# A change to a kernel

A Trainium2 kernel in raw Bass. Each change is traced through the code before it is run; then its result is given, and at the end why.

## The inputs

From the reference program:

~~~python
kernel_name = 'mk_gnn_resnorm_d4_gnn_r8_40c523'
~~~

The reference program's inputs, by name, type and shape:

~~~text
x: float32 [6250, 96]
src: int32 [106250]
dst: int32 [106250]
edge_attr_96: float32 [106250, 96]
edge_weight: float32 [106250]
L0_gnn_Wq: float32 [96, 96]
L0_gnn_bq: float32 [96]
L0_gnn_Wk: float32 [96, 96]
L0_gnn_bk: float32 [96]
L0_gnn_We: float32 [96, 96]
L0_gnn_be: float32 [96]
L0_gnn_Wv: float32 [96, 96]
L0_gnn_bv: float32 [96]
L1_gnn_W_self1: float32 [96, 96]
L1_gnn_W_neigh1: float32 [96, 96]
L1_gnn_W_pool: float32 [96, 96]
L1_gnn_b_pool: float32 [96]
L1_gnn_W_self2: float32 [96, 96]
L1_gnn_W_neigh2: float32 [96, 96]
L1_gnn_g1: float32 [96]
L1_gnn_beta1: float32 [96]
L1_gnn_g2: float32 [96]
L1_gnn_beta2: float32 [96]
L2_gnn_weight: float32 [96, 96]
L2_gnn_bias: float32 [96]
L3_gnn_W: float32 [96, 96]
L3_gnn_bias: float32 [96]
L3_gnn_gamma: float32 [96]
L3_gnn_beta: float32 [96]
~~~

## The kernel

This version passes the check below. Parts that the changes do not touch are left out, as marked.

~~~python
from contextlib import ExitStack
import concourse.bass as bass
from concourse import mybir
P = 128
TQ = 4
QE = TQ * P
GQ = 4
GP = GQ // 2
CT = 4
CN = CT * P
HEADS = 8
RJ = 8
# ... lines 13 to 19 left out
I32 = mybir.dt.int32
AX_X = mybir.AxisListType.X
# ... lines 22 to 27 left out
def wait(eng, sem, value):
    if isinstance(value, int) and value <= 0:
        return
    if isinstance(sem, Signal):
        eng.wait_ge(sem.sem, value + sem.base)
    else:
        eng.wait_ge(sem, value)
def counts(done):
    return done.sem if isinstance(done, Signal) else done
class Signal:
    def __init__(self, sem, base):
        self.sem, self.base = sem, base
class Steps:
    def __init__(self, eng, sem, pin):
        self.eng, self.sem, self.n, self.pin = eng, sem, 0, pin
    def did(self, ins):
        ins.then_inc(self.sem, 1)
        self.n += 1
    def settle(self):
        self.eng.wait_ge(self.sem, self.n)
def gnn_kernel(nc, N, E, dims, a):
    F = dims["F"]
    NT, QT, ET = node_tiles(N), q_tiles(N), edge_tiles(E)
    NP, NPQ, EP = NT * P, QT * P, ET * P
    NQ, NG = ET // TQ, ET // TQ // GQ
    NC = -(-NT // CT)
    QC = -(-QT // CT)
# ... lines 55 to 57 left out
    KV, PAIR = 2 * F, 2 * F
    SC = F + HEADS
    AGG = SC + 1
    ACC = NP + QE
    KB = 8
    assert KB * CT * KV <= ACC
    assert RP <= P and F % 32 == 0 and AGG <= P
    def tiles_of(c, n=NT):
        return range(c * CT, min(n, (c + 1) * CT))
    def upper(c):
        return sum(len(tiles_of(m)) > 2 for m in range(c + 1))
    def valid(c):
        return min(N, (c + 1) * CN) - c * CN
    def ready(c):
        left = N - min(N, (c + 1) * CN)
# ... lines 73 to 78 stand in the diff
    with ctx:
        def sb(name, shape, dt=F32):
            return ctx.enter_context(nc.sbuf_tensor(name, shape, dt))
        def sem(name):
            return ctx.enter_context(nc.semaphore(name))
# ... lines 84 to 87 left out
        kv_table = dram("kv_table", (NP, KV))
        q_table = dram("q_table", (NPQ, F))
        pair_table = dram("pair_table", (NP, PAIR))
        ci_table = dram("ci_table", (NP, F))
        h_table = dram("h_table", (NP, F))
        rank_rows = dram("rank_rows", (NQ, QE), BF16)
        keep_rows = dram("keep_rows", (NQ, QE), BF16)
        deg_row = dram("deg_row", (NT, P))
        ident = sb("ident", [P, P])
        iota_s = sb("iota_s", [P, P])
        iota_col = sb("iota_col", [P, 1])
        ones = sb("ones", [P, P])
        x_nodes = sb("x_nodes", [P, NT, F])
# ... lines 101 to 104 left out
        starts = sb("starts", [1, ET], I32)
        offs = sb("offs", [1, ET], I32)
# ... lines 107 to 109 left out
        acc = sb("acc", [P, ACC])
        acc_max = sb("acc_max", [P, ACC])
        spare = sb("spare", [P, 2 * NP])
# ... lines 113 to 127 left out
        rows = sb("rows", [P, GQ, TQ, KV])
# ... lines 129 to 132 left out
        h_new = sb("h_new", [P, 2, CT, F])
        half = sb("half", [P, 2, CT, F])
        z_inv = sb("z_inv", [P, CT, HEADS])
        stats = sb("stats", [P, 2, CT, BN_DIM])
        moments = sb("moments", [P, 2, CT, 2])
        dev = sb("dev", [P, 2, CT])
        stats_2 = sb("stats_2", [P, 2, CT, BN_DIM])
        moments_2 = sb("moments_2", [P, 2, CT, 2])
        dev_2 = sb("dev_2", [P, 2, CT])
        eps = sb("eps", [P, 1])
        small = sb("small", [P, 2, 2, CT])
        r_all = sb("r_all", [P, NT])
        s_all = sb("s_all", [P, NT])
        degree = sb("degree", [P, 4, NT])
        deg_t = sb("deg_t", [NT, P])
        deg_in, r_deg, c_in, c_out = (degree[:, m, :] for m in range(4))
        bn_stat = sb("bn_stat", [F, 2, NC, BN_DIM])
# ... lines 150 to 152 left out
        at = 0
        def carve(words):
            nonlocal at
            at += words
            return first_only[:, at - words:at]
        attr = carve(GQ * QE)[0:F1].rearrange("f (k e) -> f k e", k=GQ)
        rank_row = carve(GQ * QE // 2).bitcast(BF16).rearrange("p (k e) -> p k e", k=GQ)
        q_win = carve(GQ * TQ * F).rearrange("p (k j w) -> p k j w", k=GQ, j=TQ)
        pick = carve(2 * QE).rearrange("p (k e) -> p k e", k=2)
        at = 0
        keep_row = carve(GQ * QE // 2)[0:F].bitcast(BF16).rearrange("f (k e) -> f k e", k=GQ)
        scanned = carve(2 * QE)[0:F].rearrange("f (k e) -> f k e", k=2)
        last = carve(2 * QE).rearrange("p (k j e) -> p k j e", k=2, j=TQ)
# ... lines 166 to 171 stand in the diff
        r_wide = spare[0:F, NP:2 * NP]
        xu = spare[:, 0:NT * 2 * F].rearrange("p (t w) -> p t w", t=NT)
        at = NP
        W = RJ * P
        prep = [spare[:, at + m * W:at + (m + 1) * W] for m in range(3)]
        assert at + 3 * W + ET + 2 * NQ <= 2 * NP
        QB = 4
        assert QB * CT * F <= 3 * W
        q_all = spare[:, at:at + QB * CT * F].rearrange("p (b t w) -> p b t w", b=QB, t=CT)
        edge_i = prep[0][0:RP].bitcast(I32)
        rank_b = prep[2][0:RP, 0:W // 2].bitcast(BF16)
        edge_2 = prep[0][0:RP].bitcast(I32)
        prev_i = prep[1][0:RP].bitcast(I32)
        keep_b = prep[2][0:RP, 0:W // 2].bitcast(BF16)
        first_b = spare[:, at + 3 * W:at + 3 * W + ET].bitcast(I32)
        quad_i = spare[:, at + 3 * W + ET:at + 3 * W + ET + 2 * NQ].bitcast(I32).rearrange("p (m q) -> p m q", m=2)
        kv_out = acc[:, 0:KB * CT * KV].rearrange("p (b t w) -> p b t w", b=KB, t=CT)
        x_two = acc_max[:, 0:2 * F].rearrange("p (k f) -> p k f", k=2)
        x_two_t = acc_max[0:F1, 2 * F:2 * F + 2 * P].rearrange("f (k e) -> f k e", k=2)
        x_plus = acc_max[:, 2 * F + 2 * P:4 * F + 2 * P].rearrange("p (k f) -> p k f", k=2)
        gathered = acc_max[:, 4 * F + 2 * P:4 * F + 2 * P + 2 * CT * F].rearrange("p (b t f) -> p b t f", b=2, t=CT)
        bank = [ctx.enter_context(nc.psum_tensor(f"bank{n}", [P, 512], F32)) for n in range(8)]
        iota = bank[7][:, 0:P]
        hist = bank[6][:, 0:NT]
# ... lines 196 to 199 left out
        def over(v, n):
            return v.rearrange("p (t o) -> p t o", o=1).to_broadcast([P, v.shape[-1], n])
        iota_over = iota.rearrange("p (o e) -> p o e", o=1).to_broadcast([P, TQ, P])
        iota_over_hi = bank[7][:, 0:NT].rearrange("p (o e) -> p o e", o=1).to_broadcast([P, TQ, NT])
# ... lines 204 to 208 left out
        s_kv, s_edges, s_first, s_cols, s_src, s_quads = (sem(f"s_{n}") for n in ("kv", "edges", "first", "cols", "src", "quads"))
# ... lines 210 to 217 left out
        rows_in = sems("rows_in", GQ)
        attr_in, rank_in, keep_in = sems("attr_in", GP), sems("rank_in", GP), sems("keep_in", GP)
        win_in = sems("win_in", GQ)
        pick_done, q_done = sem("pick_done"), sem("q_done")
        prod_step, prod_done, score_step, clip_done, exp_done, msg_done = (
            sem(n) for n in ("prod_step", "prod_done", "score_step", "clip_done", "exp_done", "msg_done"))
# ... lines 224 to 235 stand in the diff
        node_var, node_dev = sem("node_var"), sem("node_dev")
        a_var, c_var, d_var, e_var = (Signal(node_var, m * NC) for m in range(4))
        a_dev, c_dev, d_dev, e_dev = (Signal(node_dev, m * NC) for m in range(4))
        e_var_2, e_dev_2 = sem("e_var_2"), sem("e_dev_2")
# ... lines 240 to 247 left out
        c_leak, c_act, c_scale, c_table, c_outs = sem("c_leak"), sem("c_act"), sem("c_scale"), sem("c_table"), sems("c_outs", 2)
        u_x, u_turned, u_cols, u_mm, u_done = (sem(f"u_{n}") for n in ("x", "turned", "cols", "mm", "done"))
        d_mm, d_sum, d_scale, d_table, d_outs = sem("d_mm"), sem("d_sum"), sem("d_scale"), sem("d_table"), sems("d_outs", 2)
# ... lines 251 to 255 left out
        assert QC - QUERIES <= PREP - 8 and NC <= PREP - 2 and PREP % GQ == 0
# ... lines 257 to 259 left out
        def rolled(eng, body, parts):
            for lo, hi, _, kind in parts:
                for i in range(lo, hi):
                    body(i, kind)
        PLAIN = [(0, 1, False, True), (1, TAIL, True, True), (TAIL, NG, False, True)]
        FIRST = [(0, PREP // GQ, False, True), (PREP // GQ, TAIL, True, True), (TAIL, NG, False, True)]
        SIDE = NT // GQ
        WITH_SIDE = [(0, 1, False, True), (1, SIDE, True, True), (SIDE, SIDE + 1, False, True),
                     (SIDE + 1, TAIL, True, False), (TAIL, NG, False, False)]
        def side_tile(q, kind):
            return kind and (not isinstance(q, int) or q < NT)
# ... lines 271 to 284 left out
        def rows_of(t, c, lo, hi):
            n = len(tiles_of(c))
            return t.rearrange("(t p) w -> p t w", p=P)[:, c * CT:c * CT + n, lo:hi]
# ... lines 288 to 291 left out
        def load_attr(sp, g, h):
            sp.dma_start(attr[0:F, 2 * h:2 * h + 2, :], a["attr_cols"][:, bass.ds(g * (2 * QE), 2 * QE)]).then_inc(attr_in[h], 16)
        def load_rank(sp, g, h):
            sp.dma_start(rank_row[:, 2 * h:2 * h + 2, :], pair_row(rank_rows, g).to_broadcast([P, 2 * QE])).then_inc(rank_in[h], 16)
        def load_keep(sp, g, h):
            sp.dma_start(keep_row[:, 2 * h:2 * h + 2, :], pair_row(keep_rows, g).to_broadcast([F, 2 * QE])).then_inc(keep_in[h], 16)
# ... lines 298 to 310 left out
        def store_pair(sp, c):
            n = len(tiles_of(c))
            wait(sp, a_x, c + 1)
            sp.dma_start(rows_of(pair_table, c, 0, F), x_nodes[:, c * CT:c * CT + n, :]).then_inc(x_outs[c % 2], 16)
            wait(sp, a_relu, c + 1)
            sp.dma_start(rows_of(pair_table, c, F, PAIR), half[:, c % 2, 0:n, :]).then_inc(relu_outs[c % 2], 16)
        def store_h(sp, c):
            wait(sp, d_table, c + 1)
            sp.dma_start(rows_of(h_table, c, 0, F), half[:, c % 2, 0:len(tiles_of(c)), :]).then_inc(d_outs[c % 2], 16)
        def store_out(sp, c):
            wait(sp, e_table, c + 1)
            n = len(tiles_of(c))
            sp.dma_start(a["out"][:, c * CT:c * CT + n, :], half[:, c % 2, 0:n, :]).then_inc(e_outs[c % 2], 16)
        @block.sync
        def _(sp):
# ... lines 326 to 331 left out
            def load_between(c):
# ... lines 333 to 339 left out
                if c == 3:
                    sp.dma_start(first_b, a["tile_first"].to_broadcast([P, ET])).then_inc(s_cols, 16)
                if c == 4:
                    sp.dma_start(rank_col[:].bitcast(I32), a["dst_cols"]).then_inc(s_cols, 16)
                if c == 5:
                    sp.dma_start(quad_i[:, 0, :], a["quad_first"].to_broadcast([P, NQ])).then_inc(s_quads, 16)
                    sp.dma_start(quad_i[:, 1, :], a["quad_before"].to_broadcast([P, NQ])).then_inc(s_quads, 16)
                if c == 6:
                    wait(sp, ranked, 1)
                    sp.dma_start(by_row(rank_rows), rank_b).then_inc(rows_out, 16)
                    sp.dma_start(beta[:], a["L3_gnn_beta"].rearrange("(o f) -> o f", o=1).to_broadcast([P, F])).then_inc(s_beta, 16)
# ... lines 351 to 383 left out
            def first_pass(i, kind):
                for h in range(GP):
                    g = i * GP + h
                    if not (static(i) and i == NG - 1):
# ... lines 388 to 397 left out
                        if static(i) and 0 < g < PREP // 2:
                            for c in (2 * g - 2, 2 * g - 1):
                                if c < NC:
                                    here = slice(c * CT, c * CT + len(tiles_of(c)))
                                    sp.dma_start(x_nodes[:, here, :], a["x_nodes"][:, here, :]).then_inc(s_nodes, 16)
                        if static(i) and g == 1:
                            sp.dma_start(rank_last[:].bitcast(I32), a["dst_next"]).then_inc(s_next, 16)
# ... lines 405 to 426 left out
            sp.dma_start(r_wide, deg_row.rearrange("(o t) p -> o (t p)", o=1).to_broadcast([F, NP])).then_inc(deg_in_wide, 16)
            def second_pass(i, kind):
                for h in range(GP):
                    g = i * GP + h
                    if not (static(i) and i == NG - 1):
                        wait(sp, scan_done, g * 2 + 2)
                        load_keep(sp, g + GP, h)
            rolled(sp, second_pass, COUNTED)
            for c in range(NC):
# ... lines 436 to 454 stand in the diff
        @block.gpsimd
        def _(pool):
            pool.memset(ident[:], 0.0).then_inc(made, 1)
            pool.wait_ge(made, 1)
            pool.affine_select(out=ident[:], in_=ident[:], compare_op=ALU.not_equal, fill=1.0, base=0,
                               pattern=[[-1, P]], channel_multiplier=1).then_inc(made, 1)
            pool.iota(iota_s[:], [[1, P]], base=0, channel_multiplier=0, allow_small_or_imprecise_dtypes=True).then_inc(made_col, 1)
            pool.iota(iota_col[:], [[0, 1]], base=0, channel_multiplier=1, allow_small_or_imprecise_dtypes=True).then_inc(made_col, 1)
            pool.wait_ge(made_col, 2)
            for n, (tile, value) in enumerate(((x_cols[F:F1, 4 * CN:NPQ], 1.0), (msg[:, :, :, SC:AGG], 1.0), (acc[:, KB * CT * KV:ACC], 0.0), (x_turn[F:F1, :], 1.0))):
                wait(pool, ready_p, n)
                pool.memset(tile, value).then_inc(ready_p, 1)
            pool.wait_ge(ready_p, 4)
# ... lines 468 to 478 stand in the diff
                wait(pool, c_slope, c + 1)
# ... lines 480 to 489 stand in the diff
            for c in range(NC):
                for m, lo in enumerate((0, 1, 4, 7, 10)):
                    if c == lo:
                        pe.wait_ge(x_in[m], 16)
# ... lines 494 to 498 left out
                for m, t in enumerate(tiles_of(c)):
                    mm = pe.matmul(bank[2 * (c % 2) + m // 2][:, (m % 2) * KV:(m % 2 + 1) * KV], x_cols[:, t * P:(t + 1) * P],
                                   w_kv, start=True, stop=True)
                mm.then_inc(kv_mm, 1)
            pe.wait_ge(s_weights, 16)
            def queries(c):
                wait(pe, q_scaled, c - 1)
                for m, t in enumerate(tiles_of(c, QT)):
                    mm = pe.matmul(bank[5 + c % 2][:, m * F:(m + 1) * F], x_cols[:, t * P:(t + 1) * P], w_q, start=True, stop=True)
                mm.then_inc(q_mm, 1)
            for c in range(QUERIES):
                queries(c)
            pe.wait_ge(kv_act, NC)
            pe.wait_ge(kv_dve, upper(NC - 1))
# ... lines 513 to 524 left out
            def offsets(q):
                _, at = nc.values_load_multi_w_load_instructions(offs[0:1, bass.ds(q * TQ, TQ)], engines=[pe.engine],
                                                                 min_val=0, max_val=QE - P, skip_runtime_bounds_check_because=NODES)
                return at
            def window(out, nrow, at, left, right):
                for j in range(TQ):
                    here = bass.ds(at[j], P) if j else slice(0, P)
                    mm = pe.matmul(out[0:nrow, here], left(j), right(j), start=(j == 0), stop=(j == TQ - 1), skip_group_check=True)
                return mm
            s0 = passes[0]
            def factors(q, i, k, js):
                if 0 in js:
                    wait(pe, attr_in[k // 2], (i + 1) * 16)
                    wait(pe, msg_done, q - 1)
                    wait(pe, pick_done, q + 1)
                    wait(pe, win_in[k], (i + 1) * 16 * TQ)
                for j in js:
                    pe.matmul(quad(bank[k % 2], F)[:, j, :], attr[:, k, j * P:(j + 1) * P], w_e, start=True, stop=True)
                    mm = pe.matmul(quad(bank[2 + k % 2], F)[:, j, :], pick[:, k % 2, j * P:(j + 1) * P], q_win[:, k, j, :], start=True, stop=True)
                if TQ - 1 in js:
                    mm.then_inc(q_done, 1)
            def aggregate0(q, k):
                at = offsets(q)
                wait(pe, same0_ready, q + 1)
                wait(pe, msg_done, q + 1)
                wait(pe, s0.copied, q)
                window(bank[4], AGG, at, lambda j: msg[:, k % 2, j, :], lambda j: same[:, k % 2, j, :]).then_inc(s0.agg_done.sem, 1)
            same0_ready = s0.same_done
            def turn_sums(c):
                wait(pe, s0.copied, ready(c) + 1)
# ... lines 555 to 565 left out
            def pool_x(c):
                wait(pe, a_cols, c + 1)
                for m, t in enumerate(tiles_of(c)):
                    mm = pe.matmul(bank[6][:, m * F:(m + 1) * F], x_turn[:, t * P:(t + 1) * P], w_pool, start=True, stop=True)
                mm.then_inc(a_pool, 1)
# ... lines 571 to 573 left out
            def first_pass(i, kind):
                for k in range(GQ):
# ... lines 576 to 592 left out
                    if query(q) is not None:
# ... lines 594 to 602 left out
                    turn_sums(c)
                for c in ripe(slot, 2):
                    turn_x(c)
                    pool_x(c)
            pe.wait_ge(deg_done, 1)
# ... lines 608 to 614 stand in the diff
                tr.then_inc(turn_done, 1)
            def back(q, k):
                wait(pe, scan_done, q + 1)
                wait(pe, peak_done, q)
                for j in range(TQ):
                    tr = pe.transpose(quad(bank[3], F)[:, j, :], scanned[:, k % 2, j * P:(j + 1) * P], ident[0:F, 0:F])
                tr.then_inc(back_done, 1)
            def sums(q, k, at):
                wait(pe, s1.same_done, q + 1)
                wait(pe, s1.copied, q)
                window(bank[2], F, at, lambda j: rows[:, k, j, 0:F], lambda j: same[:, k % 2, j, :]).then_inc(s1.agg_done.sem, 1)
            def count(q, k):
                for _, n, half_of in count_of(q, k):
                    wait(pe, hot_done, n + 1)
                    for j in range(TQ):
                        mm = pe.matmul(hist, hot_lo[:, half_of, j, :], hot_hi[:, half_of, j, :], start=(static(n) and n == 0 and j == 0),
                                       stop=(static(n) and n == NQ - 1 and j == TQ - 1), skip_group_check=True)
                    mm.then_inc(hist_done, 1)
            def select(q, k, at):
# ... lines 634 to 636 left out
                window(bank[4], F, at, lambda j: peak[:, j, :], lambda j: last[:, k % 2, j, :]).then_inc(sel_done, 1)
# ... lines 638 to 644 left out
            def norm_second(c):
# ... lines 646 to 650 left out
                pe.matmul(out, w_n2, acc_max[0:F, here], start=False, stop=True).then_inc(b_mm, 1)
# ... lines 652 to 677 left out
            for c in range(NC):
                wait(pe, c_leak, c + 1)
                wait(pe, c_act, c - 3)
                for m, t in enumerate(tiles_of(c)):
                    tr = pe.transpose(bank[(0, 1, 5, 6)[c % 4]][:, m * F:(m + 1) * F], acc[0:F, t * P:(t + 1) * P], ident[0:F, 0:F])
                tr.then_inc(c_turned, 1)
# ... lines 684 to 692 stand in the diff
                for m, t in enumerate(tiles_of(c)):
                    mm = pe.matmul(pair_of_banks[c % 2][m // 2][:, (m % 2) * 2 * F:(m % 2 + 1) * 2 * F], acc[0:nrow, t * P:(t + 1) * P],
                                   rhs[:], start=True, stop=True)
# ... lines 696 to 701 stand in the diff
                    if side_tile(q, kind):
                        wait(pe, u_x, q + 1)
                        wait(pe, u_done, q)
                        pe.transpose(bank[3][0:F, 0:P], x_two[:, k % 2, :], ident[:]).then_inc(u_turned, 1)
                    if static(q):
                        for c in ripe(q, 1):
                            wait(pe, s2.copied, ready(c) + 1)
                            products(c, F, rhs_4, d_sum, d_mm)
                    spread(s2, q, i, k)
# ... lines 711 to 722 stand in the diff
                    if static(q):
                        for c in ripe(q, 1):
# ... lines 725 to 730 stand in the diff
                products(c, F1, rhs_5, e_sum, e_mm)
        @block.scalar
        def _(act):
            act.preload_act_table_set("natural_log_exp_and_others")
            for c in range(NC):
# ... lines 736 to 738 left out
                act.copy(kv_out[:, c % KB, 0:n, :], bank[2 * (c % 2)][:, 0:n * KV].rearrange("p (t w) -> p t w", t=n)).then_inc(kv_act, 1)
            def queries(c):
# ... lines 741 to 743 left out
                act.mul(q_all[:, c % QB, 0:n, :], bank[5 + c % 2][:, 0:n * F].rearrange("p (t w) -> p t w", t=n), float(D) ** -0.5).then_inc(q_scaled, 1)
# ... lines 745 to 758 left out
            def spread(q, k, dst, nrow, src, part, summed, held, copied):
# ... lines 760 to 762 left out
                act.mul(part[0:nrow, k % 2:k % 2 + 1], dst[0:nrow, bass.ds(first, 1)], cont[0:nrow, bass.ds(q, 1)]).then_inc(counts(held), 1)
                wait(act, summed, q + 1)
                act.copy(dst[0:nrow, bass.ds(first + 1, QE - 1)], src[0:nrow, 1:QE])
                wait(act, held, q + 1)
                act.activation(dst[0:nrow, bass.ds(first, 1)], src[0:nrow, 0:1], ACT.Identity,
                               bias=part[0:nrow, k % 2:k % 2 + 1]).then_inc(counts(copied), 1)
            s0 = passes[0]
# ... lines 770 to 810 left out
            def first_pass(i, kind):
                for k in range(GQ):
# ... lines 813 to 815 left out
                    wait(act, clip_done, q + 1)
                    wait(act, s0.agg_done, q - 1)
                    act.activation(weight_of[k % 2], score[:], ACT.Exp)
                    act.activation(msg[:, k % 2, :, F:SC], score[:], ACT.Exp).then_inc(exp_done, 1)
# ... lines 820 to 836 left out
            act.copy(deg_t[:], bank[5][0:NT, 0:P]).then_inc(deg_copied, 1)
            s1 = passes[1]
# ... lines 839 to 842 left out
            def keep_part(c, second):
                wait(act, b_mm, 2 * c + 1 + second)
                act.copy(chunk(acc_max if second else acc, c), bank[5][0:F, 0:len(tiles_of(c)) * P]).then_inc(b_copy, 1)
# ... lines 846 to 873 left out
            def shifted(c):
                act.activation(chunk(acc_max, c), chunk(acc_max, c), ACT.Identity, bias=bn_a[:, 6:7], scale=bn_a[:, 1:2]).then_inc(c_part, 1)
            def table3(c):
                wait(act, c_scale, c + 1)
                wait(act, c_outs[c % 2], c // 2 * 16)
# ... lines 879 to 892 left out
            s2 = passes[2]
            def tile_row(t, q):
                return t[:, bass.ds(q, 1), :].rearrange("p o f -> p (o f)")
            def nodes4(slot):
                for c in ripe(slot, 1):
                    root(c, d_var, d_dev)
                for c in ripe(slot, 2):
                    wait(act, d_scale, c + 1)
                    wait(act, d_outs[c % 2], c // 2 * 16)
# ... lines 902 to 924 left out
            s3 = passes[3]
# ... lines 926 to 951 left out
        def _(dve):
# ... lines 953 to 956 left out
            def edge_rows():
                dve.wait_ge(s_edges, 16)
                by_tile = edge_i.rearrange("p (j e) -> p j e", j=RJ)
                dve.tensor_tensor(rank_b.rearrange("p (j e) -> p j e", j=RJ), by_tile, by_tile[:, :, 0:1].to_broadcast([RP, RJ, P]),
                                  ALU.subtract).then_inc(ranked, 1)
            def edge_columns():
# ... lines 963 to 968 left out
                dve.tensor_tensor(offs[:].rearrange("o (q t) -> o q t", t=TQ), by_quad, by_quad[:, :, 0:1].to_broadcast([1, NQ, TQ]),
                                  ALU.subtract).then_inc(offs_done, 1)
                dve.tensor_tensor(cont[:], quad_i[:, 0, :], quad_i[:, 1, :], ALU.is_equal).then_inc(offs_done, 1)
            def constants():
# ... lines 973 to 981 left out
                dve.sem_inc(prep_done, 1)
            for c in range(NC):
                n = len(tiles_of(c))
                if n > 2:
                    wait(dve, kv_mm, c + 1)
                    wait(dve, kv_outs[c % KB], c // KB * 16)
                    dve.tensor_copy(kv_out[:, c % KB, 2:n, :], bank[2 * (c % 2) + 1][:, 0:(n - 2) * KV].rearrange("p (t w) -> p t w", t=n - 2)).then_inc(kv_dve, 1)
# ... lines 989 to 998 left out
            dve.wait_ge(kv_act, NC)
            dve.memset(bank[2][:, TQ * F:QE], 0.0)
            dve.memset(bank[4][:], 0.0).then_inc(ready_v, 1)
            def ends(step):
# ... lines 1003 to 1012 left out
                if step == 3:
# ... lines 1014 to 1016 left out
                    dve.tensor_tensor(keep_b, edge_2, prev_i, ALU.is_equal).then_inc(ranked, 1)
# ... lines 1018 to 1035 left out
            s0 = passes[0]
            def picks(q, i, k):
                wait(dve, rank_in[k // 2], (i + 1) * 16)
                wait(dve, q_done, q - 1)
                dve.tensor_scalar(pick[:, k % 2, :], rank_row[:, k, :], iota_col[:, 0:1], None, ALU.is_equal).then_inc(pick_done, 1)
# ... lines 1041 to 1050 left out
            def norm_of(c, root, r, s):
                n = len(tiles_of(c))
                wait(dve, root, c + 1)
                st.did(dve.reciprocal(r, dev[:, c % 2, 0:n]))
                st.settle()
                if s is not None:
                    st.did(dve.scalar_tensor_tensor(out=s, in0=moments[:, c % 2, 0:n, 0], scalar=-1.0, in1=r, op0=ALU.mult, op1=ALU.mult))
                    st.settle()
            def nodes1(c):
                n = len(tiles_of(c))
                here = slice(c * CT, c * CT + n)
                turned = bank[5][:, 0:n * AGG].rearrange("p (t w) -> p t w", t=n)
                if c == 0:
                    dve.wait_ge(s_nodes, 16 * NC)
                wait(dve, a_turned, c + 1)
                st.did(dve.tensor_scalar(z_inv[:, 0:n, :], turned[:, :, F:SC], 1e-6, None, ALU.add))
                dve.tensor_copy(deg_in[:, here], turned[:, :, SC])
                st.settle()
                st.did(dve.reciprocal(z_inv[:, 0:n, :], z_inv[:, 0:n, :]))
                st.settle()
                st.did(dve.tensor_tensor(heads(turned[:, :, 0:F]), heads(turned[:, :, 0:F]),
                                         z_inv[:, 0:n, :].rearrange("p t (h o) -> p t h o", o=1).to_broadcast([P, n, HEADS, D]), ALU.mult))
                wait(dve, a_x, c - 1)
                st.settle()
                st.did(dve.tensor_tensor(h_new[:, c % 2, 0:n, :], turned[:, :, 0:F], x_nodes[:, here, :], ALU.add))
                st.settle()
                dve.sem_inc(a_sum, 1)
                moments_of(c, [h_new[:, c % 2, m, :] for m in range(n)], a_var)
            def scale1(c):
                n = len(tiles_of(c))
                wait(dve, a_x, c - 1)
                norm_of(c, a_dev, small[:, c % 2, 0, 0:n], small[:, c % 2, 1, 0:n])
                dve.sem_inc(a_scale, 1)
            def first_pass(i, kind):
                for k in range(GQ):
# ... lines 1086 to 1092 stand in the diff
                    dve.tensor_tensor(prod[:], quad(bank[k % 2], F), prod[:], ALU.mult).then_inc(prod_done, 1)
                    wait(dve, prod_done, q + 1)
                    dve.tensor_reduce(score[:], heads(prod[:]), AX_X, ALU.add).then_inc(score_step, 1)
                    wait(dve, score_step, q + 1)
                    dve.tensor_scalar(score[:], score[:], 5.0, -5.0, ALU.min, ALU.max).then_inc(clip_done, 1)
                    wait(dve, s0.agg_done, q - 1)
                    one_hot(same[:, k % 2], iota_over, rank_col, q, P).then_inc(s0.same_done.sem, 1)
                    for c in ripe(q, 2):
                        scale1(c)
                    wait(dve, exp_done, q + 1)
                    dve.tensor_tensor(heads(msg[:, k % 2, :, 0:F]), heads(rows[:, k, :, F:KV]),
                                      weight_of[k % 2].rearrange("p j (h o) -> p j h o", o=1).to_broadcast([P, TQ, HEADS, D]),
                                      ALU.mult).then_inc(msg_done, 1)
# ... lines 1106 to 1114 left out
            picks(0, 0, 0)
# ... lines 1116 to 1121 left out
            st.did(dve.tensor_scalar(deg_in, deg_in, 1.0, None, ALU.max))
            st.settle()
            st.did(dve.reciprocal(r_deg, deg_in))
            st.settle()
            dve.sem_inc(deg_done, 1)
            dve.wait_ge(deg_root, 1)
            st.did(dve.reciprocal(c_in, c_in))
            st.settle()
            s1 = passes[1]
            def means(c):
                wait(dve, s1.copied, ready(c) + 1)
                wait(dve, deg_in_wide, 16)
                dve.tensor_tensor(chunk(acc, c), chunk(acc, c), chunk(r_wide, c), ALU.mult).then_inc(b_mean, 1)
            def node_stats(c):
                wait(dve, b_copy, 2 * c + 2)
                dve.bn_stats(bn_stat[:, 0, c, :], acc[0:F, c * CN:c * CN + valid(c)])
                dve.bn_stats(bn_stat[:, 1, c, :], acc_max[0:F, c * CN:c * CN + valid(c)]).then_inc(b_stat, 1)
            def hots(q, k):
                for of, n, half_of in count_of(q, k):
                    wait(dve, hist_done, n - 1)
                    one_hot(hot_lo[:, half_of], iota_over, src_lo, of, P)
                    one_hot(hot_hi[:, half_of], iota_over_hi, src_hi, of, NT).then_inc(hot_done, 1)
            def second_pass(i, kind):
                for k in range(GQ):
                    q = i * GQ + k
                    wait(dve, s1.agg_done, q - 1)
                    one_hot(same[:, k % 2], iota_over, rank_col, q, P).then_inc(s1.same_done.sem, 1)
# ... lines 1149 to 1155 left out
                    dve.tensor_tensor_scan(scanned[:, k % 2, :], keep_row[:, k, :], bank[k % 2][0:F, :],
                                           0.0 if static(q) and q == 0 else scanned[:, (k - 1) % 2, QE - 1:QE],
                                           ALU.mult, ALU.max).then_inc(scan_done, 1)
# ... lines 1159 to 1172 left out
            wait(dve, b_stat, NC)
# ... lines 1174 to 1178 left out
            st.settle()
            st.did(dve.tensor_tensor(bn_a[:, 0:2], bn_a[:, 0:2], bn_par[:, 0:2], ALU.mult))
            st.settle()
            st.did(dve.tensor_tensor(bn_a[:, 2:4], bn_mv[:, :, 0], bn_a[:, 0:2], ALU.mult))
            st.settle()
            st.did(dve.tensor_tensor(bn_a[:, 4:6], bn_par[:, 2:4], bn_a[:, 2:4], ALU.subtract))
            st.settle()
            dve.tensor_tensor(bn_a[:, 6:7], bn_a[:, 4:5], bn_a[:, 5:6], ALU.add).then_inc(bn_done, 1)
            dve.wait_ge(ci_root, 1)
            st.did(dve.reciprocal(c_out, c_out))
            st.settle()
            def scale3(c):
                n = len(tiles_of(c))
                here = slice(c * CT, c * CT + n)
                norm_of(c, c_dev, r_all[:, here], s_all[:, here])
                wait(dve, c_table, c - 1)
                dve.tensor_tensor(small[:, c % 2, 0, 0:n], r_all[:, here], c_out[:, here], ALU.mult)
                dve.tensor_tensor(small[:, c % 2, 1, 0:n], s_all[:, here], c_out[:, here], ALU.mult).then_inc(c_scale, 1)
            def both(c):
                wait(dve, c_part, c + 1)
                dve.scalar_tensor_tensor(out=chunk(acc, c), in0=chunk(acc, c), scalar=bn_a[:, 0:1], in1=chunk(acc_max, c),
                                         op0=ALU.mult, op1=ALU.add).then_inc(c_both, 1)
# ... lines 1201 to 1203 left out
            for c in range(NC):
                n = len(tiles_of(c))
                here = slice(c * CT, c * CT + n)
                if c + 2 < NC:
                    both(c + 2)
                wait(dve, c_turned, c + 1)
                st.did(dve.tensor_tensor(x_nodes[:, here, :], bank[(0, 1, 5, 6)[c % 4]][:, 0:n * F].rearrange("p (t w) -> p t w", t=n),
                                         x_nodes[:, here, :], ALU.add))
                st.settle()
                dve.sem_inc(c_act, 1)
                moments_of(c, [x_nodes[:, t, :] for t in tiles_of(c)], c_var)
                if c > 0:
# ... lines 1216 to 1221 stand in the diff
                tiles = tiles_of(c)
                wait(dve, u_done, NT)
                wait(dve, d_mm, c + 1)
                for m, t in enumerate(tiles):
                    b = (bank[0], bank[1], bank[5], bank[6])[2 * (c % 2) + m // 2][:, (m % 2) * 2 * F:(m % 2 + 1) * 2 * F]
                    ins = dve.scalar_tensor_tensor(out=xu[:, t, :], in0=b, scalar=c_in[:, t:t + 1], in1=xu[:, t, :], op0=ALU.mult, op1=ALU.add)
                st.did(ins)
                st.settle()
                dve.sem_inc(d_sum, 1)
                moments_of(c, [xu[:, t, 0:F] for t in tiles], d_var)
            def scale4(c):
                here = slice(c * CT, c * CT + len(tiles_of(c)))
                norm_of(c, d_dev, r_all[:, here], s_all[:, here])
                dve.sem_inc(d_scale, 1)
            def third_pass(i, kind):
                for k in range(GQ):
# ... lines 1238 to 1243 stand in the diff
                        for c in ripe(q, 1):
                            nodes4(c)
            rolled(dve, third_pass, PLAIN)
            for slot in (NQ, NQ + 1):
# ... lines 1248 to 1251 left out
            s3 = passes[3]
# ... lines 1253 to 1255 left out
            def nodes5(c):
                wait(dve, v_done, NT)
                wait(dve, e_mm, c + 1)
                moments_of(c, [b[:, 0:F] for b in centred(c)], e_var)
            def sum5(c):
                tiles = tiles_of(c)
                norm_of(c, e_dev, r_all[:, c * CT:c * CT + len(tiles)], None)
                wait(dve, e_table, c - 1)
                for m, t in enumerate(tiles):
                    ins = dve.scalar_tensor_tensor(out=h_new[:, c % 2, m, :], in0=centred(c)[m][:, F:2 * F], scalar=r_all[:, t:t + 1],
                                                   in1=x_nodes[:, t, :], op0=ALU.mult, op1=ALU.add)
                st.did(ins)
                st.settle()
                dve.sem_inc(e_sum, 1)
                for m in range(len(tiles)):
                    ins = dve.bn_stats(stats_2[:, c % 2, m, :], h_new[:, c % 2, m, :])
                st.did(ins)
                st.settle()
# ... lines 1274 to 1276 left out
            def scale5(c):
# ... lines 1278 to 1280 left out
                st.did(dve.reciprocal(small[:, c % 2, 0, 0:n], dev_2[:, c % 2, 0:n]))
                st.settle()
                dve.scalar_tensor_tensor(out=small[:, c % 2, 1, 0:n], in0=moments_2[:, c % 2, 0:n, 0], scalar=-1.0,
                                         in1=small[:, c % 2, 0, 0:n], op0=ALU.mult, op1=ALU.mult).then_inc(e_scale, 1)
# ... lines 1285 to 1291 left out
            def fourth_pass(i, kind):
                for k in range(GQ):
                    q = i * GQ + k
                    wait(dve, s3.agg_done, q - 1)
                    for j in range(TQ):
# ... lines 1297 to 1302 stand in the diff
                                                 scalar=r_all[:, bass.ds(q, 1)], in1=beta_row, op0=ALU.mult, op1=ALU.add).then_inc(v_plus, 1)
                    if static(q):
                        nodes5_at(q)
            dve.wait_ge(s_weight, 16)
# ... lines 1307 to 1314 left out
def laid_out(inputs):
    import numpy as np
    x = np.asarray(inputs["x"])
    src, dst = np.asarray(inputs["src"]), np.asarray(inputs["dst"])
    attr, weight = np.asarray(inputs["edge_attr_96"]), np.asarray(inputs["edge_weight"])
    n, f = x.shape
    e = src.shape[0]
    nt, qt, et = node_tiles(n), q_tiles(n), edge_tiles(e)
    def padded(v, rows, value):
        out = np.full((rows,) + v.shape[1:], value, v.dtype)
        out[:v.shape[0]] = v
        return out
    xp = padded(x, qt * P, 0)
    dp = padded(dst, et * P, n)
    before = np.full((et * P,), -1, dst.dtype)
    before[1:] = dp[:-1]
    after = np.full((et * P,), -1, dst.dtype)
    after[:-1] = dp[1:]
    tiles = dp.reshape(et, P)
    return n, e, f, {
        "x_nodes": np.ascontiguousarray(xp[:nt * P].reshape(nt, P, f).transpose(1, 0, 2)),
        "x_cols": np.ascontiguousarray(xp.T),
        "dst_tiles": tiles,
        "dst_before": before.reshape(et, P),
        "dst_cols": np.ascontiguousarray(tiles.T),
        "dst_next": np.ascontiguousarray(after.reshape(et, P).T),
# ... lines 1341 to 1346 stand in the diff
        "weights": np.concatenate([np.concatenate([np.asarray(inputs[w]), np.asarray(inputs[b])[None] if b else np.zeros((1, f), x.dtype)])
                                   for w, b in _MATRICES], axis=1),
        "columns": np.stack([np.asarray(inputs[name]) for name in _COLUMNS], axis=1),
        **{name: np.ascontiguousarray(inputs[name]) for name in _ROWS},
    }
def kernel(**inputs):
# ... lines 1353 to 1362 left out
    return got.transpose(1, 0, 2).reshape(nt * P, f)[:n]
~~~

## The check

Each version is built for the chip and then run in the instruction-level simulator with its race detector on. The run must end, and the outputs must be finite and agree with the reference within bounds. A version can fail by a data race, a semaphore race, a deadlock, NaN or inf, wrong values, a read of memory that it has not written, or a refusal by the build. The simulator fills memory that was never written with NaN and refuses most reads of bytes that still belong to an earlier tile. The race detector takes semaphore waits and drains, with what follows from them, as order. Queue order serves between TensorE's matmuls and transposes, except in the row-tile case below; on another engine it does not order a compute instruction's write after an earlier compute instruction's read, whatever the distance. It also counts as data races, when nothing orders them, two engines on one PSUM bank and 32-partition quadrant, reads included; two matmuls from different row tiles of one tiling mode into one bank and quadrant; and two Pool instructions in which different Q7 cores both read or both write the same 16 partitions, the cores being counted from each operand's start partition. A wait on an engine's compute instruction covers its earlier compute instructions. Most reads of SBUF or PSUM bytes last written under another tensor's name are refused, padding included.

## Change 1, to the kernel above

~~~diff
--- before.py
+++ after.py
@@ -73,6 +73,22 @@
         return -(-(E - left) // QE) - 1
     TAIL = ready(0) // GQ
     assert TAIL > 14
+    EVERY = 3
+    PARTS = 3
+    START = NC + 2 + EVERY
+    picked = list(range(START, TAIL * GQ, EVERY))
+    piece_of = [NT * m // EVERY for m in range(EVERY + 1)]
+    order_of = {q: g for g, q in enumerate(picked)}
+    def piece(q):
+        for m in range(EVERY):
+            g = order_of.get(q + EVERY - m)
+            if g is not None:
+                return g, m
+        return None
+    def gathers(n, q):
+        return TQ - 1 if n > 1 and q in order_of else TQ
+    def arrivals(n, q):
+        return 16 * sum(gathers(m, p) for m in range(n + 1) for p in range(q % GQ, q + 1 if m == n else NQ, GQ))
     def ripe(slot, lag):
         return [c for c in range(NC) if ready(c) + lag == slot]
     ctx = ExitStack()
@@ -166,6 +182,21 @@
         peak = carve(TQ * F).rearrange("p (j f) -> p j f", j=TQ)
         hot_lo = carve(QE).bitcast(BF16).rearrange("p (k j e) -> p k j e", k=2, j=TQ)
         hot_hi = carve(TQ * 64).bitcast(BF16).rearrange("p (k j e) -> p k j e", k=2, j=TQ)[:, :, :, 0:NT]
+        FREE = 4 * F + 2 * P + 2 * CT * F
+        TW = PARTS * F // 2
+        NEAR = (ACC - FREE) // (TW * CT) * CT
+        near = acc_max[:, FREE:FREE + NEAR * TW].bitcast(BF16).rearrange("p (t w) -> p t w", t=NEAR)
+        at = 0
+        far = carve((NT - NEAR) * TW).bitcast(BF16).rearrange("p (t w) -> p t w", t=NT - NEAR)
+        stage = carve(2 * CT * F).rearrange("p (b t f) -> p b t f", b=2, t=CT)
+        left = carve(CT * F).rearrange("p (t f) -> p t f", t=CT)
+        src_row = carve(2 * P).bitcast(I32).rearrange("p (b e) -> p b e", b=2)
+        away = carve(P)
+        hundreds = carve(NT)
+        found = spare[:, NT * 2 * F:NT * 2 * F + NT * P // 2].bitcast(BF16).rearrange("p (t e) -> p t e", t=NT)
+        assert NT * 2 * F + NT * P // 2 <= 2 * NP
+        def exact(t, n=1):
+            return near[:, t:t + n, :] if t < NEAR else far[:, t - NEAR:t - NEAR + n, :]
         weight_col = src_hi
         x_cols = acc_max[0:F1, 0:NPQ]
         x_turn = spare[0:F1, 0:NP]
@@ -224,12 +255,16 @@
         turn_done, scan_done, back_done, peak_done, last_done, sel_done, hot_done, hist_done = (
             sem(n) for n in ("turn_done", "scan_done", "back_done", "peak_done", "last_done", "sel_done", "hot_done", "hist_done"))
         max_held, max_copied = sem("max_held"), sem("max_copied")
+        stage_in, src_in = ([Signal(x, 16 * NG) for x in of] for of in (attr_in, rank_in))
+        staged, away_done, found_done, found_used, fetched = (
+            Signal(x, NQ) for x in (prod_step, score_step, clip_done, exp_done, prod_done))
         edge_sems = [sem(n) for n in ("same_done", "agg_done", "held", "copied")]
         class Pass:
             def __init__(self, n):
                 self.n = n
                 self.same_done, self.agg_done, self.held, self.copied = (Signal(x, n * NQ) for x in edge_sems)
-                self.rows = n * NG * 16 * TQ
+                self.n = n
+                self.picks = (n - 2) * len(picked)
         passes = [Pass(n) for n in range(4)]
         a_turned, a_sum, a_scale, a_x, a_turned_x, a_cols, a_pool, a_relu = (
             sem(f"a_{n}") for n in ("turned", "sum", "scale", "x", "turned_x", "cols", "pool", "relu"))
@@ -436,19 +471,36 @@
                 wait(sp, c_table, c + 1)
                 sp.dma_start(rows_of(ci_table, c, 0, F), half[:, c % 2, 0:len(tiles_of(c)), :]).then_inc(c_outs[c % 2], 16)
             sp.dma_start(weight_col[:], a["weight_cols"]).then_inc(s_weight, 16)
+            def load_stage(n, c):
+                wait(sp, staged, (n - 2) * NC + c - 1)
+                m = len(tiles_of(c))
+                sp.dma_start(stage[:, c % 2, 0:m, :], rows_of(ci_table if n == 2 else h_table, c, 0, F)).then_inc(stage_in[c % 2].sem, 16)
+            def load_sources(n, g):
+                wait(sp, away_done, (n - 2) * len(picked) + g - 1)
+                t = picked[g] * TQ + TQ - 1
+                sp.dma_start(src_row[:, g % 2, :], a["src_rows"][t:t + 1, :].to_broadcast([P, P])).then_inc(src_in[g % 2].sem, 16)
+            def load_table(n, outs):
+                for b in range(2):
+                    wait(sp, outs[b], 16 * len(range(b, NC, 2)))
+                for c in range(NC):
+                    load_stage(n, c)
+                for g in range(len(picked)):
+                    load_sources(n, g)
+            load_table(2, c_outs)
             for slot in range(NQ + 2):
                 for c in ripe(slot, 2):
                     store_h(sp, c)
+            load_table(3, d_outs)
             for slot in range(NQ + 3):
                 for c in ripe(slot, 3):
                     store_out(sp, c)
             for b in range(2):
                 wait(sp, e_outs[b], 16 * len(range(b, NC, 2)))
-        def edge_pass_pool(pool, table, width, freed):
+        def edge_pass_pool(pool, n, table, width, freed):
             for q in range(NQ):
                 k = q % GQ
                 wait(pool, freed, q - GQ + 1)
-                for j in range(TQ):
+                for j in range(gathers(n, q)):
                     t = q * TQ + j
                     pool.indirect_dma_start(rows[:, k, j, 0:width], None, table,
                                             bass.IndirectOffsetOnAxis(ap=src_idx[:, t:t + 1], axis=0)).then_inc(rows_in[k], 16)
@@ -468,11 +520,11 @@
             pool.wait_ge(s_src, 16)
             for b in range(KB):
                 wait(pool, kv_outs[b], 16 * len(range(b, NC, KB)))
-            edge_pass_pool(pool, kv_table, KV, msg_done)
+            edge_pass_pool(pool, 0, kv_table, KV, msg_done)
             for b in range(2):
                 wait(pool, x_outs[b], 16 * len(range(b, NC, 2)))
                 wait(pool, relu_outs[b], 16 * len(range(b, NC, 2)))
-            edge_pass_pool(pool, pair_table, PAIR, passes[1].agg_done)
+            edge_pass_pool(pool, 1, pair_table, PAIR, passes[1].agg_done)
             for c in range(NC):
                 wait(pool, c_both, c + 1)
                 pool.tensor_scalar(chunk(acc_max, c), chunk(acc, c), 0.0, -0.99, ALU.min, ALU.mult).then_inc(c_slope, 1)
@@ -480,10 +532,10 @@
                 pool.tensor_tensor(chunk(acc, c), chunk(acc, c), chunk(acc_max, c), ALU.add).then_inc(c_leak, 1)
             for b in range(2):
                 wait(pool, c_outs[b], 16 * len(range(b, NC, 2)))
-            edge_pass_pool(pool, ci_table, F, passes[2].agg_done)
+            edge_pass_pool(pool, 2, ci_table, F, passes[2].agg_done)
             for b in range(2):
                 wait(pool, d_outs[b], 16 * len(range(b, NC, 2)))
-            edge_pass_pool(pool, h_table, F, passes[3].agg_done)
+            edge_pass_pool(pool, 3, h_table, F, passes[3].agg_done)
         @block.tensor
         def _(pe):
             pe.wait_ge(s_kv, 16)
@@ -608,7 +660,7 @@
             pe.transpose(bank[5][0:NT, 0:P], r_deg, ident[:]).then_inc(deg_turned, 1)
             s1 = passes[1]
             def turn_rows(q, i, k):
-                wait(pe, rows_in[k], s1.rows + (i + 1) * 16 * TQ)
+                wait(pe, rows_in[k], arrivals(1, q))
                 wait(pe, scan_done, q - 1)
                 for j in range(TQ):
                     tr = pe.transpose(bank[k % 2][0:F, j * P:(j + 1) * P], rows[:, k, j, F:PAIR], ident[:])
@@ -684,9 +736,21 @@
             def spread(s, q, i, k):
                 at = offsets(q)
                 wait(pe, s.same_done, q + 1)
-                wait(pe, rows_in[k], s.rows + (i + 1) * 16 * TQ)
+                wait(pe, rows_in[k], arrivals(s.n, q))
+                if q in order_of:
+                    wait(pe, fetched, s.picks + order_of[q] + 1)
                 wait(pe, s.copied, q - 1)
                 window(bank[2 + 2 * (k % 2)], F, at, lambda j: rows[:, k, j, 0:F], lambda j: same[:, k % 2, j, :]).then_inc(s.agg_done.sem, 1)
+            def fetch(s, q):
+                at = piece(q)
+                if at is None:
+                    return
+                g, m = at
+                wait(pe, found_done, (s.picks + g) * EVERY + m + 1)
+                for t in range(piece_of[m], piece_of[m + 1]):
+                    mm = pe.matmul(bank[0][:, 0:PARTS * F], found[:, t, :], exact(t)[:, 0, :], start=(t == 0), stop=(t == NT - 1),
+                                   skip_group_check=True)
+                mm.then_inc(found_used.sem, 1)
             pair_of_banks = ((bank[0], bank[1]), (bank[5], bank[6]))
             def products(c, nrow, rhs, freed, done):
                 wait(pe, freed, c - 1)
@@ -696,6 +760,7 @@
                 mm.then_inc(done, 1)
             s2 = passes[2]
             pe.wait_ge(ones_row, 1)
+            wait(pe, c_act, NC)
             def third_pass(i, kind):
                 for k in range(GQ):
                     q = i * GQ + k
@@ -711,12 +776,14 @@
                     if side_tile(q, kind):
                         wait(pe, u_cols, q + 1)
                         pe.matmul(bank[3][:, P:P + 2 * F], x_two_t[:, k % 2, :], rhs_u[:], start=True, stop=True).then_inc(u_mm, 1)
+                    fetch(s2, q)
             rolled(pe, third_pass, WITH_SIDE)
             for c in ripe(NQ, 1):
                 wait(pe, s2.copied, ready(c) + 1)
                 products(c, F, rhs_4, d_sum, d_mm)
             s3 = passes[3]
             pe.wait_ge(ones_row, 2)
+            wait(pe, d_sum, NC)
             def fourth_pass(i, kind):
                 for k in range(GQ):
                     q = i * GQ + k
@@ -725,6 +792,7 @@
                             wait(pe, s3.copied, ready(c) + 1)
                             products(c, F1, rhs_5, e_sum, e_mm)
                     spread(s3, q, i, k)
+                    fetch(s3, q)
             rolled(pe, fourth_pass, PLAIN)
             for c in ripe(NQ, 1):
                 wait(pe, s3.copied, ready(c) + 1)
@@ -1086,7 +1154,7 @@
                     q = i * GQ + k
                     if not (static(q) and q == NQ - 1):
                         picks(q + 1, i if k < GQ - 1 else i + 1, (k + 1) % GQ)
-                    wait(dve, rows_in[k], s0.rows + (i + 1) * 16 * TQ)
+                    wait(dve, rows_in[k], arrivals(0, q))
                     wait(dve, q_done, q + 1)
                     dve.tensor_tensor(prod[:], quad(bank[2 + k % 2], F), rows[:, k, :, 0:F], ALU.mult).then_inc(prod_step, 1)
                     wait(dve, prod_step, q + 1)
@@ -1216,6 +1284,41 @@
                     scale3(c - 1)
             scale3(NC - 1)
             s2 = passes[2]
+            def make_exact(s, c):
+                n = len(tiles_of(c))
+                x = stage[:, c % 2, 0:n, :]
+                part = [exact(c * CT, n)[:, :, m * F:(m + 1) * F] for m in range(PARTS)]
+                wait(dve, stage_in[c % 2], ((s.n - 2) * len(range(c % 2, NC, 2)) + c // 2 + 1) * 16)
+                st.did(dve.tensor_copy(part[0], x))
+                st.settle()
+                st.did(dve.tensor_tensor(left[:, 0:n, :], x, part[0], ALU.subtract))
+                st.settle()
+                dve.sem_inc(staged.sem, 1)
+                st.did(dve.tensor_copy(part[1], left[:, 0:n, :]))
+                st.settle()
+                st.did(dve.tensor_tensor(part[2], left[:, 0:n, :], part[1], ALU.subtract))
+                st.settle()
+            def find(s, q):
+                at = piece(q)
+                if at is None:
+                    return
+                g, m = at
+                if m == 0:
+                    wait(dve, src_in[g % 2], ((s.n - 2) * len(range(g % 2, len(picked), 2)) + g // 2 + 1) * 16)
+                    st.did(dve.tensor_scalar(away, src_row[:, g % 2, :], iota_col[:, 0:1], None, ALU.subtract))
+                    st.settle()
+                    dve.sem_inc(away_done.sem, 1)
+                lo, hi = piece_of[m], piece_of[m + 1]
+                wait(dve, found_used, (s.picks + g - 1) * EVERY + m + 1)
+                dve.tensor_tensor(found[:, lo:hi, :], away.rearrange("p (o e) -> p o e", o=1).to_broadcast([P, hi - lo, P]),
+                                  over(hundreds[:, lo:hi], P), ALU.is_equal).then_inc(found_done.sem, 1)
+            def take(s, q, k):
+                n = s.picks + order_of[q]
+                wait(dve, found_used, (n + 1) * EVERY)
+                dve.tensor_reduce(rows[:, k, TQ - 1, 0:F], bank[0][:, 0:PARTS * F].rearrange("p (m f) -> p f m", m=PARTS), AX_X,
+                                  ALU.add).then_inc(fetched.sem, 1)
+            st.did(dve.tensor_scalar(hundreds, iota_s[:, 0:NT], float(P), None, ALU.mult))
+            st.settle()
             dve.memset(x_two_t[F:F1, :, :], 1.0).then_inc(ones_row, 1)
             dve.memset(acc[F:F1, 0:NP], 1.0).then_inc(ones_row, 1)
             def nodes4(c):
@@ -1238,6 +1341,11 @@
                     q = i * GQ + k
                     wait(dve, s2.agg_done, q - 1)
                     one_hot(same[:, k % 2], iota_over, rank_col, q, P).then_inc(s2.same_done.sem, 1)
+                    if q in order_of:
+                        take(s2, q, k)
+                    if 0 < q <= NC:
+                        make_exact(s2, q - 1)
+                    find(s2, q)
                     if static(q):
                         for c in ripe(q, 2):
                             scale4(c)
@@ -1297,6 +1405,11 @@
                         at = bass.ds(q * TQ + j, 1)
                         ins = dve.tensor_scalar(same[:, k % 2, j, :], iota_s[:], rank_col[:, at], weight_col[:, at], ALU.is_equal, ALU.mult)
                     ins.then_inc(s3.same_done.sem, 1)
+                    if q in order_of:
+                        take(s3, q, k)
+                    if 0 < q <= NC:
+                        make_exact(s3, q - 1)
+                    find(s3, q)
                     if side_tile(q, kind):
                         wait(dve, v_done, q - 1)
                         dve.scalar_tensor_tensor(out=x_plus[:, k % 2, :], in0=xu[:, bass.ds(q, 1), 0:F].rearrange("p o f -> p (o f)"),
@@ -1341,6 +1454,7 @@
         "tile_first": np.ascontiguousarray(tiles[:, 0]).reshape(1, et),
         "quad_first": np.ascontiguousarray(tiles[::TQ, 0]).reshape(1, et // TQ),
         "quad_before": np.ascontiguousarray(before.reshape(et, P)[::TQ, 0]).reshape(1, et // TQ),
+        "src_rows": padded(src, et * P, n).reshape(et, P),
         "src_cols": np.ascontiguousarray(padded(src, et * P, n).reshape(et, P).T),
         "weight_cols": np.ascontiguousarray(padded(weight, et * P, 0).reshape(et, P).T),
         "attr_cols": np.ascontiguousarray(padded(attr, et * P, 0).T),
~~~

### Trace

1. The diff in order.
- Helpers: `picked` (every third quad from NC+5 up to TAIL*GQ), `piece`, `gathers`, `arrivals`.
- Views: `near` in `acc_max`; `far`, `stage`, `left`, `src_row`, `away`, `hundreds` in `first_only`; `found` in `spare`.
- Semaphores: `stage_in`, `src_in` reuse `attr_in`, `rank_in`; `staged`, `away_done`, `found_done`, `found_used`, `fetched` reuse five pass-0 semaphores. `Pass` loses `rows` and gains `picks`.
- Sync: `load_table(2, c_outs)` and `load_table(3, d_outs)`.
- Pool: a picked quad issues three gathers in passes 2 and 3.
- PE: `arrivals` waits, a `fetched` wait, `fetch` into bank 0, entry waits on `c_act` and `d_sum`.
- DVE: `make_exact`, `find`, `take`, `hundreds`.
- Host: `src_rows`.

2. Arithmetic of the replacement. `away` is src minus the partition, and `found` is `away == 128*t`, so it is 1 only where src = 128t+p. `rows_of` puts row 128t+p at partition p, tile t, which matches `exact(t)`. The product sums `found` times three bf16 parts. `part[0]` rounds x, `left` holds the remainder, `part[1]` rounds that, and `part[2]` takes the rest, so the three parts hold about 24 bits. `take` adds them over m into `rows[:, k, 3, 0:F]`. Pass 2 stages `ci_table` and pass 3 `h_table`, the same tables as the gathers. The values agree.

3. Is every `exact` byte written before use? `make_exact` runs at q = 1..NC for c = 0..NC-1 and so covers all NT tiles. The first `find` is at q = START-3 = NC+2. NEAR is a multiple of CT, so no chunk straddles `near` and `far`. PE waits on `found_done`, a DVE instruction later than every `make_exact`. Padding rows are multiplied by zero and so must be finite; `rows_of` stores whole tiles and the x padding is zero. Nothing printed makes them NaN.

4. Space. For F = 96, TW = 144 and FREE = 384+256+768 = 1408. With NT = 43 as a trial, ACC = 6016, NEAR = 4608//576*4 = 32, and the `first_only` part takes 11*144+768+384+256+128+43 = 3163 words. The pass-0 carve takes 2048+1024+1536+1024 = 5632. `found` needs 192*NT+64*NT = 256*NT, equal to 2*NP, so the assert holds with equality. No tensor is added.

5. Do the new views overwrite something live? `near` starts after `gathered`, the last small view printed in `acc_max`. The chunks of `acc_max` end with Pool's `c_leak`; PE turns after it and DVE waits `c_turned` for every c before pass 2. The `first_only` views of pass 1 precede `b_stat`. Sync's DMAs into `stage` and `src_row` follow all of `c_outs`, which follow `c_table` and `c_scale`, hence pass 1. `found` lies above `xu`; `r_wide` in that range was last read in `means`. DVE's own earlier reads are followed by `st.settle()` waits before these writes.

6. Semaphore bases. `prod_step`, `prod_done`, `score_step`, `clip_done` and `exp_done` each rise once per quad in pass 0, so base NQ is right. `attr_in[h]` and `rank_in[h]` get one load per i, NG in all, so base 16*NG is right. `exp_done` changes incrementer from ACT to PE, but pass 1 and its waits stand between. No wait can be met by the wrong increment.

7. `rows_in`. `arrivals(0, q)` is 64*(i+1), the old count. In pass 2 an unpicked quad adds 64 and a picked one 48, and `arrivals(3, q)` sums earlier passes over all quads of the slot. Pool issues exactly `gathers(n, q)`. Within a pass the slot's next batch waits `freed`, and each later pass starts behind Pool's waits for the stores before it (`x_outs` and `relu_outs`, `c_outs`, `d_outs`), so no later gather fills an earlier count.

8. Buffer turns. Stage c waits `staged >= c-1`, meaning c-2 was consumed, raised after the subtraction settled. At n = 3, c = 0 the wait is NC-1, which misses the last chunk if NC is odd. Is that a race? `load_table` first waits all of `d_outs`, stored after `d_sum`, and DVE's `d_sum` increments follow every `make_exact` of pass 2. The same waits cover `src_row`. Within a pass, source g waits for `away` of g-2, its slot's previous reader.

9. `away` on DVE: the write for g+1 could meet the read by `find` of g, m = 2, and DVE queue order does not serve. With p the picked quad, pieces run at p-3, p-2, p-1; the next `away` is written at q = p after `take`. `take` waits `found_used >= (g+1)*3`, PE's third piece, which waited `found_done >= 3g+3`. That closes the read. `found[lo:hi]` waits `(g-1)*3+m+1`, exactly the previous use of that piece.

10. Bank 0. PE enters pass 2 after `c_act` = NC, so DVE's last read of the turned bank is over. The group runs t = 0..NT-1 over three quads; only t = 0 starts and nothing else printed writes bank 0 meanwhile. `products` begins at ready(0)+1, while the last fetch is before TAIL*GQ <= ready(0). The Trainium skill says a bank × quadrant may not be accessed by two engines at once: `take` reads after `found_used`, and PE's spread of p waits `fetched` before the fetch of that same quad. Pass 3 enters after `d_sum` = NC. The output of 288 fp32 fits one bank.

11. `rows[:, k, 3, :]`: does `take` overtake the reader of q-4? DVE has waited `s2.agg_done >= q-1`, which covers spread q-4 and the gathers it waited for. Pool's next gather at q+4 waits `agg_done` of q, after `fetched`.

12. Deadlock. At q, PE needs `same_done` and `fetched` of q; DVE needs PE's fetch of q-1, which needs `find` of q-1, already issued. Sync holds `store_h` behind the last source load, which needs only `away` of g-2, a quad earlier than ready(0)+2 where the first store ripens. `d_sum` needs from PE only work issued before pass 3. No cycle appears.

13. Legality. The matmul is bf16 by bf16 into fp32 PSUM; the reduce has one PSUM input and fp32 output; the int32 row is converted exactly below 2^24, as the Trainium skill states for VectorE. Operands start at partition 0. `left` does not clash with the parameter of `window` or the local in `ready`.

14. The riskiest access is `take` reading bank 0 beside PE's next piece, closed by the `fetched` wait in `spread` and the `found_used` wait in `take`. No fault stands in the printed lines; the elided size of `first_only` and ACT's bank use leave some doubt. The forecast is a pass.

Verdict before the run: it passes the check (chance of passing: 82 in 100).

### Result

The version passed the check.

## Why change 1 passed

A near version failed with a semaphore race:

~~~text
SemaphoreRace: DVE (I-85963) waits for semaphore $157 attr_in0 >= 848, which can be met by SP (I-7007) (incremented it to 848) and also by SP (I-7008) (incremented it to 864): on hardware the wait may pass after either.
~~~

From that version to this one:

~~~diff
--- before.py
+++ after.py
@@ -256,5 +256,5 @@
             sem(n) for n in ("turn_done", "scan_done", "back_done", "peak_done", "last_done", "sel_done", "hot_done", "hist_done"))
         max_held, max_copied = sem("max_held"), sem("max_copied")
-        stage_in, src_in = Signal(attr_in[0], 16 * NG), Signal(rank_in[0], 16 * NG)
+        stage_in, src_in = ([Signal(x, 16 * NG) for x in of] for of in (attr_in, rank_in))
         staged, away_done, found_done, found_used, fetched = (
             Signal(x, NQ) for x in (prod_step, score_step, clip_done, exp_done, prod_done))
@@ -475,9 +475,9 @@
                 wait(sp, staged, (n - 2) * NC + c - 1)
                 m = len(tiles_of(c))
-                sp.dma_start(stage[:, c % 2, 0:m, :], rows_of(ci_table if n == 2 else h_table, c, 0, F)).then_inc(stage_in.sem, 16)
+                sp.dma_start(stage[:, c % 2, 0:m, :], rows_of(ci_table if n == 2 else h_table, c, 0, F)).then_inc(stage_in[c % 2].sem, 16)
             def load_sources(n, g):
                 wait(sp, away_done, (n - 2) * len(picked) + g - 1)
                 t = picked[g] * TQ + TQ - 1
-                sp.dma_start(src_row[:, g % 2, :], a["src_rows"][t:t + 1, :].to_broadcast([P, P])).then_inc(src_in.sem, 16)
+                sp.dma_start(src_row[:, g % 2, :], a["src_rows"][t:t + 1, :].to_broadcast([P, P])).then_inc(src_in[g % 2].sem, 16)
             def load_table(n, outs):
                 for b in range(2):
@@ -1289,5 +1289,5 @@
                 x = stage[:, c % 2, 0:n, :]
                 part = [exact(c * CT, n)[:, :, m * F:(m + 1) * F] for m in range(PARTS)]
-                wait(dve, stage_in, ((s.n - 2) * NC + c + 1) * 16)
+                wait(dve, stage_in[c % 2], ((s.n - 2) * len(range(c % 2, NC, 2)) + c // 2 + 1) * 16)
                 st.did(dve.tensor_copy(part[0], x))
                 st.settle()
@@ -1305,5 +1305,5 @@
                 g, m = at
                 if m == 0:
-                    wait(dve, src_in, (s.picks + g + 1) * 16)
+                    wait(dve, src_in[g % 2], ((s.n - 2) * len(range(g % 2, len(picked), 2)) + g // 2 + 1) * 16)
                     st.did(dve.tensor_scalar(away, src_row[:, g % 2, :], iota_col[:, 0:1], None, ALU.subtract))
                     st.settle()
~~~

The riskiest place is the pair of loads that sync keeps in flight. `wait(sp, staged, (n - 2) * NC + c - 1)` lets the load of chunk c+1 start before chunk c has landed.

In the near version both loads raised one `stage_in`, and DVE waited for `((s.n - 2) * NC + c + 1) * 16`. The message shows this: the wait for `attr_in0 >= 848` could be met by I-7007 (to 848) or I-7008 (to 864), 16 apart. In that version only `load_stage` raises `attr_in[0]` above its base of `16 * NG`, and `make_exact` holds the only printed DVE wait on it, so these are the loads of two consecutive chunks. The Trainium skill's DMA page states the rule: the 16 engines of a DMA finish independently, so a later DMA's early increments can fill an earlier one's count. It asks for one semaphore per in-flight slot; on trn2 stale data was measured, so the near version could harm a chip run.

Here `.then_inc(stage_in[c % 2].sem, 16)` splits the count by slot, and DVE waits for `c // 2 + 1` loads on it. The next load on that semaphore, c+2, needs `staged` at c+1, raised only after DVE's wait for chunk c. Between passes `load_table(3, d_outs)` first waits for all stores, which follow pass 2's `make_exact`. `src_in[g % 2]` works the same way through `away_done`; its single-semaphore form has no message of its own.

The trace in hindsight. The forecast was right. Step 8 decided it: "Stage c waits `staged >= c-1`, meaning c-2 was consumed" is also what leaves one load in flight per parity semaphore. The trace used it for the buffers only. Step 6 had said "No wait can be met by the wrong increment" from bases, counts and the waits of pass 1; the conclusion holds, but the two overlapping loads, the real risk, were never tested there.

Step 4 rested on a trial NT, and steps 3, 5 and 10 on left-out lines for padding, earlier views and bank use. The pass settles step 14's doubt about the size of `first_only`, and the one about ACT's bank use for the simulator only; a chip run is not run.

To carry over. When a change adds double-buffered DMA loads, check for each wait that the next load on the same semaphore cannot be issued until that wait has passed or the loads it counts have landed; with two loads in flight and a wait for the first alone, each slot needs its own semaphore.
